# Causal multi-head attention followed by an expert-choice mixture of experts

A Trainium2 kernel in raw Bass, and a series of changes to it. Each change is traced through the code, then its result is given.

The first phase runs normalised causal attention over 16 batches of 256 tokens in units of four heads, with loops on the Pool, Scalar, Vector and Tensor engines that work on different units at once. The second phase picks 64 tokens per expert, gathers them with matmuls against 0/1 `pick` matrices, runs a two-layer Gelu network for eight experts, and scatters the results back into `x_all`. Operands of the precise products are split into a high and a low part, such as `w1_hi` and `w1_lo`, and multiplied in three matmuls. Two-slot buffers hold values in flight, and `put` reuses the first four rows of `w1_raw`. Within a phase, order between engines comes from counting semaphores that one instruction raises and another engine waits on.

## The inputs

The reference program's inputs, by name, type and shape:

~~~text
L0_attn_x: float32 [16, 256, 128]
L0_attn_Wq: float32 [128, 128]
L0_attn_Wk: float32 [128, 128]
L0_attn_Wv: float32 [128, 1024]
L0_attn_Wo: float32 [1024, 128]
L0_ffn_gate_w: float32 [128, 8]
L0_ffn_w1: float32 [8, 128, 512]
L0_ffn_w2: float32 [8, 512, 128]
~~~

## The kernel

This version passes the check below. Parts that the changes do not touch are left out, as marked.

~~~python
import numpy as np
import concourse.bass as bass
from concourse import mybir
from contextlib import ExitStack
F32 = mybir.dt.float32
F32R = mybir.dt.float32r
BF16 = mybir.dt.bfloat16
ALU = mybir.AluOpType
ACT = mybir.ActivationFunctionType
AX = mybir.AxisListType
P = 128
B, T, D = 16, 256, 128
TB = T // P
H, DK, DV = 16, 8, 64
HG = 4
G = H // HG
ROWS = P // HG
UNITS = B * G
E, FF = 8, 512
CAP = 2 * T // E
HC = FF // P
EPS = 1e-5
MASKED = -1e30
RING = 2
def has(index, n):
    return not isinstance(index, int) or 0 <= index < n
def await_count(engine, sem, count):
    if not isinstance(count, int) or count > 0:
        engine.wait_ge(sem, count)
def bcast(ap, axis, n):
    ap = ap.unsqueeze(axis)
    shape = list(ap.shape)
    shape[axis] = n
    return ap.broadcast_to(shape)
def f32(ap):
    return ap.bitcast(F32)
def block_kernel(nc, x, w_q, w_k, w_v, w_o, gate_w, w1, w2, out):
    x_tiles = x.rearrange("b (t p) d -> p (b t) d", p=P)
    out_tiles = out.rearrange("b (t p) d -> p (b t) d", p=P)
    with ExitStack() as ctx:
        def sb(name, shape, dt=F32, scope=ctx):
            return scope.enter_context(nc.sbuf_tensor(name, shape, dt))
        def sem(name, scope=ctx):
            return scope.enter_context(nc.semaphore(name))
# ... lines 45 to 56 left out
def attention(nc, x_tiles, w_q, w_k, w_v, w_o, gate_w, w1, w2,
              x_all, xg_hi, xg_lo, gate_logit, ident, w1_raw, w2_sb, experts_loaded):
    with ExitStack() as ctx:
        def sb(name, shape, dt=F32):
            return ctx.enter_context(nc.sbuf_tensor(name, shape, dt))
        def ps(name, shape):
            return ctx.enter_context(nc.psum_tensor(name, shape, F32))
        def sem(name):
            return ctx.enter_context(nc.semaphore(name))
# ... lines 66 to 164 left out
        XPART = B // 4
        def batches(engine, batch):
            for b in range(-2, 4):
                batch(b, b % 2)
            with engine.Fori(2, (B - 2) // 2) as pair:
                for k in range(2):
                    batch(pair * 2 + k, k)
            for b in range(B - 2, B + 3):
                batch(b, b % 2)
        block = ctx.enter_context(nc.Block())
        @block.sync
        def _(sp):
            sp.dma_start(x_all[:, 0:XPART * TB, :], x_tiles[:, 0:XPART * TB, :]).then_inc(x_loaded[0], 16)
            sp.dma_start(wqk_raw[:, 0, :], w_q).then_inc(wqk_loaded, 16)
            sp.dma_start(wqk_raw[:, 1, :], w_k).then_inc(wqk_loaded, 16)
            sp.dma_start(wv_raw[:, :], w_v).then_inc(wv_loaded, 16)
            sp.dma_start(wo_sb[:, :, :], w_o.rearrange("(c p) n -> p c n", p=P)).then_inc(wo_loaded, 16)
            sp.dma_start(gate_sb[:, :], gate_w).then_inc(wo_loaded, 16)
            for i in range(1, 4):
                part = slice(i * XPART * TB, (i + 1) * XPART * TB)
                sp.dma_start(x_all[:, part, :], x_tiles[:, part, :]).then_inc(x_loaded[i], 16)
            sp.dma_start(w1_raw[:, :, :], w1.rearrange("e c h -> c e h")).then_inc(experts_loaded, 16)
            sp.dma_start(w2_sb[:, :, :, :], w2.rearrange("e (k p) c -> p e k c", p=P)).then_inc(experts_loaded, 16)
        @block.gpsimd
        def _(pool):
            nc.gpsimd.memset(ident[:, :], 0.0).then_inc(consts, 1)
            nc.gpsimd.memset(ident_bf[:, :], 0.0).then_inc(consts, 1)
            nc.gpsimd.memset(causal[:, :], 0.0).then_inc(consts, 1)
            nc.gpsimd.memset(neg_half[:, :], -0.5)
            nc.gpsimd.memset(eps_sb[:, :], EPS).then_inc(consts, 1)
            pool.wait_ge(consts, 4)
            for m in (ident, ident_bf):
                nc.gpsimd.affine_select(out=m[:, :], in_=m[:, :], compare_op=ALU.not_equal, fill=1.0, base=0,
                                        pattern=[[-1, P]], channel_multiplier=1).then_inc(consts2, 1)
            nc.gpsimd.affine_select(out=causal[:, :], in_=causal[:, :], compare_op=ALU.is_ge, fill=MASKED,
                                    base=0, pattern=[[-1, P]], channel_multiplier=1).then_inc(consts2, 1)
            pool.wait_ge(lows_ready, 2)
            def batch(b, par):
                for j in range(G):
                    u, r = b * G + j, j % RING
                    if has(u, UNITS):
                        pool.wait_ge(inv0, u + 1)
                        await_count(pool, t_done, (u - 1) * 3)
                        nc.gpsimd.tensor_tensor(
                            probn[r][:, 0:HG * P].rearrange("p (i k) -> p i k", i=HG),
                            prob[r][:, 0:HG * P].rearrange("p (i k) -> p i k", i=HG),
                            bcast(inv[:, r, 0, :], 2, P), ALU.mult).then_inc(normed, 1)
                    if has(u + 2, UNITS):
                        pool.wait_ge(qk_ready, u + 3)
                        await_count(pool, s1_done, u + 1)
                        nc.gpsimd.tensor_tensor(k_diag[r][:, :, :], bcast(f32(kT[r][:, :]), 1, HG),
                                                bcast(own_block[:, :], 2, T), ALU.mult).then_inc(k_ready, 1)
                    if j == 3 and has(b + 2, B):
                        pool.wait_ge(stats1, b + 3)
                        nc.gpsimd.tensor_tensor(var1[:, :], mv1[:, :, 1], eps_sb[:, :], ALU.add).then_inc(var1_done, 1)
                        pool.wait_ge(var1_done, b + 3)
                        nc.gpsimd.tensor_tensor(rstd1[:, :], var1[:, :], neg_half[:, :], ALU.pow).then_inc(rstd1_done, 1)
                    if j == 0 and has(b - 2, B):
                        pool.wait_ge(stats2, b - 1)
                        nc.gpsimd.tensor_tensor(var2[:, :], mv2[:, :, 1], eps_sb[:, :], ALU.add).then_inc(var2_done, 1)
                        pool.wait_ge(var2_done, b - 1)
                        nc.gpsimd.tensor_tensor(rstd2[:, :], var2[:, :], neg_half[:, :], ALU.pow).then_inc(rstd2_done, 1)
                    if has(u, UNITS):
                        pool.wait_ge(inv1, u + 1)
                        nc.gpsimd.tensor_tensor(
                            probn[r][:, HG * P:].rearrange("p (i k) -> p i k", i=HG),
                            prob[r][:, HG * P:].rearrange("p (i k) -> p i k", i=HG),
                            bcast(inv[:, r, 1, :], 2, T), ALU.mult).then_inc(normed, 1)
            batches(pool, batch)
        @block.scalar
        def _(act):
            act.wait_ge(wqk_loaded, 32)
            for w in range(2):
                nc.scalar.activation(wqk_hi[:, w, :, :, :],
                                     bcast(wqk_raw[:, w, :].rearrange("p (h d) -> p h d", h=H), 2, 4),
                                     ACT.Copy, scale=(DK ** -0.5 if w == 0 else 1.0)).then_inc(w_hi, 1)
            act.wait_ge(wv_loaded, 16)
            nc.scalar.activation(wv_hi[:, :], wv_raw[:, :], ACT.Copy).then_inc(w_hi, 1)
            def exps(r, block_, scores, keys, first, done):
                for i in range(HG):
                    last = nc.scalar.activation(
                        prob[r][:, first + i * keys:first + (i + 1) * keys], scores[:, i, :], ACT.Exp,
                        bias=neg_max[:, r, block_, i:i + 1], accum_out=sums[:, r, block_, i:i + 1])
                last.then_inc(done, 1)
            def batch(b, par):
                for j in range(G):
                    u = b * G + j
                    r1, r2, rm = (j + 1) % RING, j % RING, (j + 1) % RING
                    if has(u + 2, UNITS):
                        act.wait_ge(qk_done, u + 3)
                        await_count(act, qk_ready, u + 1)
                        nc.scalar.activation(qk_hi[r2][:, :, :],
                                             misc_ps[(3 * j) % 2][:, :].rearrange("p (a t) -> p a t", a=2),
                                             ACT.Copy).then_inc(qk_hi_done, 1)
                    if has(u + 1, UNITS):
                        act.wait_ge(max0, u + 2)
                        await_count(act, normed, u * 2)
                        exps(r1, 0, s0_ps, P, 0, exp0)
                    if has(u - 1, UNITS):
                        act.wait_ge(t_done, (u - 1) * 3 + 1)
                        await_count(act, ctx_done, u - 2)
                        nc.scalar.activation(probT[rm][:, 0:512], t_ps[rm][:, :], ACT.Copy).then_inc(t_act, 1)
                    if j == 1 and has(b + 1, B):
                        act.wait_ge(xT_done, b + 2)
                        nc.scalar.activation(xT_hi[1 - par][:, :], misc_ps[(3 * j + 1) % 2][:, 0:T],
                                             ACT.Copy).then_inc(xT_hi_done, 1)
                    if has(u + 1, UNITS):
                        act.wait_ge(max1, u + 2)
                        exps(r1, 1, s1_ps, T, HG * P, exp1)
                    if has(u + 2, UNITS):
                        w, q = u + 2, (j + 2) % G
                        vb = par if j < 2 else 1 - par
                        act.wait_ge(v_done, w + 1)
                        await_count(act, ctx_done, w - q - G)
                        nc.scalar.activation(v_sb[vb][:, q % 2, (q // 2) * 512:(q // 2 + 1) * 512],
                                             misc_ps[(3 * j) % 2][:, :], ACT.Copy).then_inc(v_ready, 1)
                    if has(u - 1, UNITS):
                        act.wait_ge(t_done, (u - 1) * 3 + 2)
                        nc.scalar.activation(probT[rm][:, 512:1024], t_ps[1 - rm][:, :], ACT.Copy).then_inc(t_act, 1)
                    if j == 2 and has(b - 2, B):
                        act.wait_ge(xn2_ready, b - 1)
                        nc.scalar.activation(xg_hi[:, bass.ds((b - 2) * TB, TB), :], xn2[:, :, :],
                                             ACT.Copy).then_inc(xg_hi_done, 1)
            batches(act, batch)
        @block.vector
        def _(dve):
            nc.vector.memset(low_row[:, :, :, :, :], 0.0).then_inc(low_rows, 1)
            dve.wait_ge(low_rows, 1)
            nc.vector.memset(low_row[:, 0, :, 2:4, :], -1.0)
            nc.vector.memset(low_row[:, 1, :, 1, :], -1.0)
            nc.vector.memset(low_row[:, 1, :, 3, :], -1.0).then_inc(low_rows, 1)
            dve.wait_ge(low_rows, 2)
            dve.wait_ge(consts2, 3)
            nc.vector.tensor_tensor(low_diag[:, :, :], low_row[:, :, :, :, :].rearrange("p a i r d -> p a (i r d)"),
                                    bcast(ident[:, :], 1, 2), ALU.mult).then_inc(low_diags, 1)
            dve.wait_ge(low_diags, 1)
            nc.vector.tensor_reduce(out=minus_low[:, :], in_=low_diag[:, :, :], axis=AX.X,
                                    op=ALU.add).then_inc(lows_ready, 1)
            nc.vector.tensor_reduce(out=own_block[:, :], in_=ident[:, :].rearrange("p (i r) -> p i r", i=HG),
                                    axis=AX.X, op=ALU.add).then_inc(lows_ready, 1)
            dve.wait_ge(lows_ready, 1)
            dve.wait_ge(w_hi, 2)
            nc.vector.scalar_tensor_tensor(
                out=wqk_lo[:, 0, :, 0, :],
                in0=wqk_raw[:, 0, :].rearrange("p (h d) -> p h d", h=H), scalar=DK ** -0.5,
                in1=f32(wqk_hi[:, 0, :, 0, :]), op0=ALU.mult, op1=ALU.subtract).then_inc(w_lo, 1)
            nc.vector.tensor_tensor(wqk_lo[:, 1, :, 0, :], wqk_raw[:, 1, :].rearrange("p (h d) -> p h d", h=H),
                                    f32(wqk_hi[:, 1, :, 0, :]), ALU.subtract).then_inc(w_lo, 1)
            dve.wait_ge(w_lo, 2)
            for w in range(2):
                nc.vector.tensor_copy(wqk_lo[:, w, :, 1:4, :], bcast(f32(wqk_lo[:, w, :, 0, :]), 2, 3)).then_inc(w_lo, 1)
            dve.wait_ge(w_hi, 3)
            nc.vector.tensor_tensor(wv_lo[:, :], wv_raw[:, :], f32(wv_hi[:, :]), ALU.subtract).then_inc(w_lo, 1)
            def norm_stats(src, bn, mv, bn_done, bn_count, stats_done):
                nc.vector.memset(holds_wait[:, :], 0.0)
                for tb in range(TB):
                    last = nc.vector.bn_stats(bn[:, tb, :], src(tb))
                last.then_inc(bn_done, 1)
                dve.wait_ge(bn_done, bn_count)
                nc.vector.memset(holds_wait[:, :], 0.0)
                for tb in range(TB):
                    last = nc.vector.bn_aggr(mv[:, tb, :], bn[:, tb, :])
                last.then_inc(stats_done, 1)
            def norm(dst, src, mv, rstd, done):
                for tb in range(TB):
                    last = nc.vector.tensor_scalar(dst[:, tb, :], src(tb), mv[:, tb, 0:1], rstd[:, tb:tb + 1],
                                                   ALU.subtract, ALU.mult)
                last.then_inc(done, 1)
            def batch(b, par):
                for j in range(G):
                    u = b * G + j
                    r1, r2, rm = (j + 1) % RING, j % RING, (j + 1) % RING
                    if has(u + 2, UNITS):
# ... lines 338 to 345 left out
                        nc.vector.scalar_tensor_tensor(out=kT[r2][:, :], in0=f32(qk_hi[r2][:, 1, :]),
                                                       scalar=minus_low[:, 1:2], in1=qk_ps[:, 1, :],
                                                       op0=ALU.mult, op1=ALU.add).then_inc(qk_ready, 1)
                    if has(u + 1, UNITS):
                        dve.wait_ge(s1_done, u + 2)
# ... lines 351 to 357 left out
                    if j == 1 and has(b + 1, B):
                        dve.wait_ge(xT_hi_done, b + 2)
                        nc.vector.tensor_tensor(xT_lo[1 - par][:, :], extra[:, 0:T], f32(xT_hi[1 - par][:, :]),
                                                ALU.subtract).then_inc(xT_ready, 1)
                    if j == 2 and has(b - 2, B):
                        dve.wait_ge(x2T_done, b - 1)
                        await_count(dve, gate_done, b - 2)
                        nc.vector.tensor_copy(xn2T[:, :], extra[:, 0:T]).then_inc(x2T_ready, 1)
                    if j == 3 and has(b - 1, B):
                        tiles = bass.ds((b - 1) * TB, TB)
                        dve.wait_ge(wo_done, b)
                        nc.vector.tensor_tensor(x_all[:, tiles, :], extra[:, 0:T].rearrange("p (t d) -> p t d", t=TB),
                                                x_all[:, tiles, :], ALU.add).then_inc(x1_ready, 1)
                    if has(u + 1, UNITS):
                        dve.wait_ge(exp0, u + 2)
                        nc.vector.reciprocal(inv[:, r1, 0, :], sums[:, r1, 0, :]).then_inc(inv0, 1)
                    if has(u - 2, UNITS):
                        cb = par if j >= 2 else 1 - par
                        g = (j - 2) % G
                        dve.wait_ge(ctx_done, u - 1)
                        await_count(dve, wo_done, b - 1 if j >= 2 else b - 2)
                        nc.vector.tensor_copy(ctxT[cb][:, 2 * g:2 * g + 2, :], ctx_ps[:, :, :]).then_inc(ctx_ready, 1)
                    if j == 0 and has(b + 1, B):
# ... lines 381 to 392 left out
                    if j == 2 and has(b - 2, B):
                        dve.wait_ge(xg_hi_done, b - 1)
                        tiles = bass.ds((b - 2) * TB, TB)
                        nc.vector.tensor_tensor(xg_lo[:, tiles, :], xn2[:, :, :], f32(xg_hi[:, tiles, :]),
                                                ALU.subtract).then_inc(xg_lo_done, 1)
                    if j == 2 and has(b + 2, B):
                        if isinstance(b, int) and b == -2:
                            dve.wait_ge(x_loaded[0], 16)
                        if isinstance(b, int) and b == 2:
                            for i in range(1, 4):
                                dve.wait_ge(x_loaded[i], 16)
                        norm_stats(lambda tb: x_all[:, (b + 2) * TB + tb, :], bn6, mv1, bn1_done, b + 3, stats1)
                    if j == 3 and has(b - 1, B):
                        dve.wait_ge(x1_ready, b)
                        await_count(dve, rstd2_done, b - 1)
                        norm_stats(lambda tb: x_all[:, (b - 1) * TB + tb, :], bn6b, mv2, bn2_done, b, stats2)
                    if has(u - 1, UNITS):
                        dve.wait_ge(t_done, (u - 1) * 3 + 3)
                        await_count(dve, ctx_done, u - 2)
                        nc.vector.tensor_copy(probT[rm][:, 1024:1536], t_ps[rm][:, :]).then_inc(t_dve, 1)
                    if has(u + 1, UNITS):
                        dve.wait_ge(exp1, u + 2)
                        nc.vector.reciprocal(inv[:, r1, 1, :], sums[:, r1, 1, :]).then_inc(inv1, 1)
            batches(dve, batch)
        @block.tensor
        def _(pe):
            pe.wait_ge(consts2, 3)
            pe.wait_ge(w_hi, 3)
            pe.wait_ge(w_lo, 5)
            pe.wait_ge(wo_loaded, 32)
            def split_product(out_, w_h, w_l, x_h, x_l):
                nc.tensor.matmul(out_, w_h, x_h, start=True, stop=False)
                nc.tensor.matmul(out_, w_h, x_l, start=False, stop=False)
                return nc.tensor.matmul(out_, w_l, x_h, start=False, stop=True)
            def wo_product(to, context, tb):
                chunks = H * DV // P
                for c in range(chunks):
                    last = nc.tensor.matmul(to[:, tb * D:(tb + 1) * D], context[:, c, tb * P:(tb + 1) * P],
                                            wo_sb[:, c, :], start=(c == 0), stop=(c == chunks - 1))
                return last
            def batch(b, par):
                for j in range(G):
                    u = b * G + j
                    r1, r2, rm = (j + 1) % RING, j % RING, (j + 1) % RING
                    if has(u + 1, UNITS):
                        pe.wait_ge(k_ready, u + 2)
                        await_count(pe, exp1, u + 1)
                        for i in (0, 2):
                            nc.tensor.matmul(s1_ps[:, i:i + 2, :], qT[r1][:, P:T], k_diag[r1][:, i:i + 2, :],
                                             start=True, stop=False)
                            last = nc.tensor.matmul(s1_ps[:, i:i + 2, P:T], ident_bf[:, :], bcast(causal[:, :], 1, 2),
# ... lines 444 to 447 left out
                    if has(u - 1, UNITS):
# ... lines 449 to 452 left out
                        for f in range(2):
                            await_count(pe, *((t_act, w * 2) if f == 0 else (t_dve, w)))
                            t = t_ps[rm if f == 0 else 1 - rm][:, :].rearrange("p (i q) -> p i q", i=2)
                            for i in range(2):
# ... lines 457 to 499 left out
                    if has(u + 3, UNITS):
# ... lines 501 to 503 left out
                        qk_ps = misc_ps[(3 * j + 1) % 2]
                        pe.wait_ge(xT_ready, b + 1 if j < 1 else b + 2)
                        await_count(pe, *[(gate_ready, b - 2), (xT_ready, b + 2 if has(b + 1, B) else B), (x2T_ready, b - 1),
                                          (x1_ready, b)][j])
                        for a in range(2):
# ... lines 509 to 538 left out
def experts(nc, out_tiles, x_all, xg_hi, xg_lo, gate_logit, ident, w1_raw, w2_sb, experts_loaded):
    with ExitStack() as ctx:
        def sb(name, shape, dt=F32):
            return ctx.enter_context(nc.sbuf_tensor(name, shape, dt))
        def ps(name, shape):
            return ctx.enter_context(nc.psum_tensor(name, shape, F32))
        def sem(name):
            return ctx.enter_context(nc.semaphore(name))
        TILES = B * TB
        EP = E // 2
        QB = 4
        STEPS = range(-4, B + 6)
# ... lines 551 to 558 left out
        left = sb("left", [P, T])
        top8 = sb("top8", [P, CAP // 8, 8])
        taken = sb("taken", [P, T])
        zeros = sb("zeros", [P, T])
        running = sb("running", [P, T])
        slot_of = sb("slot_of", [P, T])
        slotT = sb("slotT", [P, TB, B, E])
        slot_no = sb("slot_no", [P, CAP])
        pick = [sb(f"pick{r}", [P, TB, E * CAP], F32R) for r in range(RING)]
        xin_hi = [sb(f"xin_hi{r}", [P, E, QB, CAP], F32R) for r in range(RING)]
        xin_lo = [sb(f"xin_lo{r}", [P, E, QB, CAP], F32R) for r in range(RING)]
        hT = [sb(f"hT{r}", [P, 2, HC, QB * CAP]) for r in range(RING)]
        y_sb = [sb(f"y_sb{r}", [P, QB, EP, D]) for r in range(RING)]
        put = [w1_raw[:, r * TB:(r + 1) * TB, :] for r in range(RING)]
        putT = [sb(f"putT{r}", [P, EP, T]) for r in range(RING)]
        pick_hi_ps = ps("pick_hi_ps", [P, E, CAP])
        pick_lo_ps = ps("pick_lo_ps", [P, E, CAP])
        h_ps = [ps(f"h_ps{r}", [P, 2, QB * CAP]) for r in range(RING)]
        y_ps = ps("y_ps", [P, QB, D])
        putT_ps = ps("putT_ps", [P, EP, T])
        out_ps = ps("out_ps", [P, TB, D])
        def picked_ps(b):
            if b < QB and b % 2:
                turned = putT_ps[:, :, :].rearrange("p (a e) (s t) -> p a (e s) t", a=2, s=T // CAP)
                return turned[:, 0, :, :], turned[:, 1, :, :]
            return pick_hi_ps[:, :, :], pick_lo_ps[:, :, :]
        def picked_before(b):
            return b - 1 if b < QB else b
        numbered = sem("numbered")
        route = sem("route")
        weight_done = sem("weight_done")
        probsT_done = sem("probsT_done")
        rounds = sem("rounds")
        slots_done = sem("slots_done")
        slotT_done = sem("slotT_done")
        slotT_ready = sem("slotT_ready")
        w1_hi_done = sem("w1_hi_done")
        w1_ready = sem("w1_ready")
        pick_ready = sem("pick_ready")
        pick_done = sem("pick_done")
        xin_hi_ready = sem("xin_hi_ready")
        xin_lo_ready = sem("xin_lo_ready")
        h_done = sem("h_done")
        h_ready = sem("h_ready")
# ... lines 603 to 610 left out
        block = ctx.enter_context(nc.Block())
        @block.sync
        def _(sp):
            with sp.Fori(0, B) as b:
                sp.wait_ge(out_ready, b + 1)
                sp.dma_start(out_tiles[:, bass.ds(b * TB, TB), :], x_all[:, bass.ds(b * TB, TB), :]).then_inc(stored, 16)
            sp.wait_ge(stored, 16 * B)
        @block.gpsimd
        def _(pool):
            nc.gpsimd.iota(slot_no[:, :], pattern=[[1, CAP]], base=1, channel_multiplier=0,
                           allow_small_or_imprecise_dtypes=True).then_inc(numbered, 1)
            nc.gpsimd.memset(zeros[:, :], 0.0).then_inc(numbered, 1)
            pool.wait_ge(experts_loaded, 32)
            for ep in range(EP):
                pair = slice(2 * ep, 2 * ep + 2)
                pool.wait_ge(w1_hi_done, ep + 1)
                nc.gpsimd.tensor_tensor(w1_lo[:, pair, :], w1_raw[:, pair, :], f32(w1_hi[:, pair, :]),
                                        ALU.subtract).then_inc(w1_ready, 1)
        @block.scalar
        def _(act):
            act.wait_ge(route, 2)
            nc.scalar.activation(weight[:, :, :], shifted[:, :, :], ACT.Exp).then_inc(weight_done, 1)
            act.wait_ge(experts_loaded, 32)
            for ep in range(EP):
                pair = slice(2 * ep, 2 * ep + 2)
                nc.scalar.activation(w1_hi[:, pair, :], w1_raw[:, pair, :], ACT.Copy).then_inc(w1_hi_done, 1)
            for n in STEPS:
                b = n + 4
                if has(b, B):
                    act.wait_ge(pick_done, b + 1)
                    await_count(act, h_done, (b // QB - 1) * 16)
                    nc.scalar.activation(xin_hi[b // QB % RING][:, :, b % QB, :], picked_ps(b)[0],
                                         ACT.Copy).then_inc(xin_hi_ready, 1)
                if has(n, B):
                    await_count(act, y_done, n - 1)
                    for k in range(4):
                        act.wait_ge(h_done, 4 * n + k + 1)
                        nc.scalar.activation(hT[n % RING][:, k // 2, 2 * (k % 2):2 * (k % 2) + 2, :],
                                             h_ps[k % 2][:, :, :], ACT.Gelu).then_inc(h_ready, 1)
                b = n - 5
                if has(b, B):
                    act.wait_ge(putT_done, b + 1)
                    await_count(act, out_done, b - 1)
                    nc.scalar.activation(putT[b % RING][:, :, :], putT_ps[:, :, :], ACT.Copy).then_inc(putT_ready, 1)
        @block.vector
        def _(dve):
            nc.vector.tensor_reduce(out=neg_top[:, :], in_=gate_logit[:, :, :], axis=AX.X, op=ALU.max,
                                    negate=True).then_inc(route, 1)
            dve.wait_ge(route, 1)
            nc.vector.tensor_tensor(shifted[:, :, :], gate_logit[:, :, :], bcast(neg_top[:, :], 2, E),
                                    ALU.add).then_inc(route, 1)
            dve.wait_ge(weight_done, 1)
            nc.vector.tensor_reduce(out=total[:, :], in_=weight[:, :, :], axis=AX.X, op=ALU.add).then_inc(route, 1)
            dve.wait_ge(route, 3)
            nc.vector.reciprocal(inv_total[:, :], total[:, :]).then_inc(route, 1)
# ... lines 666 to 673 left out
            for k in range(CAP // 8):
# ... lines 675 to 677 left out
                nc.vector.match_replace(out=left[:, :], in_to_replace=top8[:, k, :], in_values=left[:, :],
                                        imm_value=-1.0).then_inc(rounds, 1)
            dve.wait_ge(rounds, 2 * (CAP // 8) + 1)
            nc.vector.tensor_scalar(taken[:, :], left[:, :], 0.0, None, ALU.is_lt).then_inc(slots_done, 1)
            dve.wait_ge(slots_done, 1)
            dve.wait_ge(numbered, 2)
            nc.vector.tensor_tensor_scan(running[:, :], taken[:, :], zeros[:, :], 0.0, ALU.add, ALU.add).then_inc(slots_done, 1)
            dve.wait_ge(slots_done, 2)
            nc.vector.tensor_tensor(slot_of[:, :], running[:, :], taken[:, :], ALU.mult).then_inc(slots_done, 1)
# ... lines 687 to 690 left out
            def picks(b):
                if has(b, B):
                    await_count(dve, pick_done, b - 1)
                    for tb in range(TB):
                        last = nc.vector.tensor_tensor(
                            pick[b % RING][:, tb, :].rearrange("p (e s) -> p e s", e=E),
                            bcast(slot_no[:, :], 1, E), bcast(slotT[:, tb, b, :], 2, CAP), ALU.is_equal)
                    last.then_inc(pick_ready, 1)
            picks(0)
            for n in STEPS:
                picks(n + 5)
                b = n + 4
                if has(b, B):
                    dve.wait_ge(pick_done, b + 1)
                    await_count(dve, h_done, (b // QB - 1) * 16)
                    nc.vector.tensor_copy(xin_lo[b // QB % RING][:, :, b % QB, :], picked_ps(b)[1]).then_inc(xin_lo_ready, 1)
                m = n - 1
                if has(m, B):
                    dve.wait_ge(y_done, m + 1)
                    await_count(dve, out_done, (m // QB - 1) * QB)
                    nc.vector.tensor_copy(y_sb[m // QB % RING][:, :, m % EP, :], y_ps[:, :, :]).then_inc(y_ready, 1)
                b = n - 4
                if has(b, B):
                    if b == 0:
                        dve.wait_ge(w1_ready, EP)
                        dve.wait_ge(w1_hi_done, EP)
                    await_count(dve, putT_done, b - 1)
                    for tb in range(TB):
                        for e in range(E):
                            last = nc.vector.tensor_scalar(
                                put[b % RING][:, tb, e * CAP:(e + 1) * CAP], slot_no[:, :],
                                slotT[:, tb, b, e:e + 1], probs[:, tb, b, e:e + 1], ALU.is_equal, ALU.mult)
                    last.then_inc(put_ready, 1)
                b = n - 6
                if has(b, B):
                    dve.wait_ge(out_done, b + 1)
                    nc.vector.tensor_tensor(x_all[:, b * TB:(b + 1) * TB, :], out_ps[:, :, :],
                                            x_all[:, b * TB:(b + 1) * TB, :], ALU.add).then_inc(out_ready, 1)
        @block.tensor
        def _(pe):
            pe.wait_ge(route, 5)
            for tb in range(TB):
                last = nc.tensor.transpose(h_ps[0][:, 0, tb * P:(tb + 1) * P], probs[:, tb, :, :].rearrange("p b e -> p (b e)"), ident[:, :])
            last.then_inc(probsT_done, 1)
            pe.wait_ge(slots_done, 3)
            for tb in range(TB):
                last = nc.tensor.transpose(h_ps[1][:, 0, tb * P:(tb + 1) * P], slot_of[:, tb * P:(tb + 1) * P], ident[:, :])
            last.then_inc(slotT_done, 1)
            pe.wait_ge(slotT_ready, 1)
            for n in STEPS:
                b = n + 4
                if has(b, B):
                    pe.wait_ge(pick_ready, b + 1)
                    await_count(pe, xin_hi_ready, picked_before(b))
                    await_count(pe, xin_lo_ready, picked_before(b))
                    for part, to in zip((xg_hi, xg_lo), picked_ps(b)):
                        for tb in range(TB):
                            last = nc.tensor.matmul(to, part[:, b * TB + tb, :], pick[b % RING][:, tb, :],
                                                    start=(tb == 0), stop=(tb == TB - 1))
                    last.then_inc(pick_done, 1)
                if has(n, B):
                    if n < EP:
                        pe.wait_ge(w1_ready, n + 1)
                    quarter = n // QB
                    pe.wait_ge(xin_hi_ready, (quarter + 1) * QB)
                    pe.wait_ge(xin_lo_ready, (quarter + 1) * QB)
                    for k in range(4):
                        e = 2 * (n % EP) + k // 2
                        await_count(pe, h_ready, 4 * n + k - 1)
                        for c in range(2):
                            hidden = slice((2 * (k % 2) + c) * P, (2 * (k % 2) + c + 1) * P)
                            xh = xin_hi[quarter % RING][:, e, :, :].rearrange("p b s -> p (b s)")
                            xl = xin_lo[quarter % RING][:, e, :, :].rearrange("p b s -> p (b s)")
                            to = h_ps[k % 2][:, c, :]
                            nc.tensor.matmul(to, w1_hi[:, e, hidden], xh, start=True, stop=False)
                            nc.tensor.matmul(to, w1_hi[:, e, hidden], xl, start=False, stop=False)
                            last = nc.tensor.matmul(to, w1_lo[:, e, hidden], xh, start=False, stop=True)
                        last.then_inc(h_done, 1)
                m = n - 1
                if has(m, B):
                    pe.wait_ge(h_ready, 4 * (m + 1))
                    await_count(pe, y_ready, m)
                    for q in range(QB):
                        for c in range(HC):
                            for half in range(2):
                                last = nc.tensor.matmul(y_ps[half * CAP:(half + 1) * CAP, q, :],
                                                        hT[m % RING][:, half, c, q * CAP:(q + 1) * CAP],
                                                        w2_sb[:, 2 * (m % EP) + half, c, :],
# ... lines 779 to 790 left out
                if has(b, B):
                    pe.wait_ge(putT_ready, b + 1)
                    pe.wait_ge(y_ready, (b // QB + 1) * EP)
                    await_count(pe, out_ready, b)
                    for tb in range(TB):
# ... lines 796 to 800 left out
INPUTS = ["L0_attn_x", "L0_attn_Wq", "L0_attn_Wk", "L0_attn_Wv", "L0_attn_Wo",
          "L0_ffn_gate_w", "L0_ffn_w1", "L0_ffn_w2"]
def kernel(**inputs):
# ... lines 804 to 807 left out
    for name in INPUTS:
        a = np.ascontiguousarray(inputs[name])
        arrays[f"in_{name}"] = a
        aps.append(nc.dram_tensor(f"in_{name}", a.shape, mybir.dt.from_np(a.dtype), kind="ExternalInput").ap())
    result = nc.dram_tensor("out_0", [B, T, D], F32, kind="ExternalOutput").ap()
# ... lines 813 to 816 left out
~~~

## The check

Each version is built for the chip and then run in the instruction-level simulator with its race detector on. The run must end, and the outputs must be finite and agree with the reference within bounds. A version can fail by a data race (a PSUM bank conflict among them), a semaphore race, a deadlock, NaN or inf, wrong values, a read of memory that it has not written, or a refusal by the build. The simulator fills memory that was never written with NaN and refuses most reads of bytes that still belong to an earlier tile.

## Change 1, to the kernel above

~~~diff
--- before.py
+++ after.py
@@ -620,26 +620,18 @@
             nc.gpsimd.iota(slot_no[:, :], pattern=[[1, CAP]], base=1, channel_multiplier=0,
                            allow_small_or_imprecise_dtypes=True).then_inc(numbered, 1)
             nc.gpsimd.memset(zeros[:, :], 0.0).then_inc(numbered, 1)
-            pool.wait_ge(experts_loaded, 32)
-            for ep in range(EP):
-                pair = slice(2 * ep, 2 * ep + 2)
-                pool.wait_ge(w1_hi_done, ep + 1)
-                nc.gpsimd.tensor_tensor(w1_lo[:, pair, :], w1_raw[:, pair, :], f32(w1_hi[:, pair, :]),
-                                        ALU.subtract).then_inc(w1_ready, 1)
         @block.scalar
         def _(act):
             act.wait_ge(route, 2)
             nc.scalar.activation(weight[:, :, :], shifted[:, :, :], ACT.Exp).then_inc(weight_done, 1)
             act.wait_ge(experts_loaded, 32)
-            for ep in range(EP):
-                pair = slice(2 * ep, 2 * ep + 2)
-                nc.scalar.activation(w1_hi[:, pair, :], w1_raw[:, pair, :], ACT.Copy).then_inc(w1_hi_done, 1)
+            nc.scalar.activation(w1_hi[:, :, :], w1_raw[:, :, :], ACT.Copy).then_inc(w1_hi_done, 1)
             for n in STEPS:
                 b = n + 4
                 if has(b, B):
                     act.wait_ge(pick_done, b + 1)
                     await_count(act, h_done, (b // QB - 1) * 16)
-                    nc.scalar.activation(xin_hi[b // QB % RING][:, :, b % QB, :], picked_ps(b)[0],
+                    nc.scalar.activation(xin_hi[b // QB % RING][:, :, b % QB, :], pick_hi_ps[:, :, :],
                                          ACT.Copy).then_inc(xin_hi_ready, 1)
                 if has(n, B):
                     await_count(act, y_done, n - 1)
@@ -703,7 +695,10 @@
                 if has(b, B):
                     dve.wait_ge(pick_done, b + 1)
                     await_count(dve, h_done, (b // QB - 1) * 16)
-                    nc.vector.tensor_copy(xin_lo[b // QB % RING][:, :, b % QB, :], picked_ps(b)[1]).then_inc(xin_lo_ready, 1)
+                    nc.vector.tensor_copy(xin_lo[b // QB % RING][:, :, b % QB, :], pick_lo_ps[:, :, :]).then_inc(xin_lo_ready, 1)
+                if n == -4:
+                    dve.wait_ge(w1_hi_done, 1)
+                    nc.vector.tensor_tensor(w1_lo[:, :, :], w1_raw[:, :, :], f32(w1_hi[:, :, :]), ALU.subtract).then_inc(w1_ready, 1)
                 m = n - 1
                 if has(m, B):
                     dve.wait_ge(y_done, m + 1)
@@ -712,8 +707,7 @@
                 b = n - 4
                 if has(b, B):
                     if b == 0:
-                        dve.wait_ge(w1_ready, EP)
-                        dve.wait_ge(w1_hi_done, EP)
+                        dve.wait_ge(w1_ready, 1)
                     await_count(dve, putT_done, b - 1)
                     for tb in range(TB):
                         for e in range(E):
@@ -741,16 +735,16 @@
                 b = n + 4
                 if has(b, B):
                     pe.wait_ge(pick_ready, b + 1)
-                    await_count(pe, xin_hi_ready, picked_before(b))
-                    await_count(pe, xin_lo_ready, picked_before(b))
-                    for part, to in zip((xg_hi, xg_lo), picked_ps(b)):
+                    await_count(pe, xin_hi_ready, b)
+                    await_count(pe, xin_lo_ready, b)
+                    for part, to in ((xg_hi, pick_hi_ps), (xg_lo, pick_lo_ps)):
                         for tb in range(TB):
-                            last = nc.tensor.matmul(to, part[:, b * TB + tb, :], pick[b % RING][:, tb, :],
+                            last = nc.tensor.matmul(to[:, :, :], part[:, b * TB + tb, :], pick[b % RING][:, tb, :],
                                                     start=(tb == 0), stop=(tb == TB - 1))
                     last.then_inc(pick_done, 1)
                 if has(n, B):
-                    if n < EP:
-                        pe.wait_ge(w1_ready, n + 1)
+                    if n == 0:
+                        pe.wait_ge(w1_ready, 1)
                     quarter = n // QB
                     pe.wait_ge(xin_hi_ready, (quarter + 1) * QB)
                     pe.wait_ge(xin_lo_ready, (quarter + 1) * QB)
~~~

The change splits w1 in one Scalar copy and one Vector subtraction in place of four paired steps on Scalar and Pool, and sends every pick into `pick_hi_ps` and `pick_lo_ps`. Two things are to be checked: whether both reads of `w1_raw` finish before `put` overwrites it, and whether each batch's pick matmuls start only after the previous batch's copies out of `pick_hi_ps` and `pick_lo_ps`.

Scalar waits for `experts_loaded` at 32 and reads all of `w1_raw` in one copy into `w1_hi`, ahead of its step loop, which brings `w1_hi_done` to 1. Vector waits for that 1 at `n == -4`, and its subtraction brings `w1_ready` to 1. `put` aliases rows 0 to 3 of `w1_raw`; Vector first writes it at `b == 0`, where `n` is 4, after `dve.wait_ge(w1_ready, 1)`. That count implies the subtraction and, through `w1_hi_done`, the Scalar copy, so both reads are over. The Tensor engine's wait for 1 at `n == 0` covers all eight experts, because one instruction writes the whole of `w1_lo`.

The pick matmuls of batch `b` wait for `xin_hi_ready` and `xin_lo_ready` at `b`. Scalar adds one per copy out of `pick_hi_ps`, and Vector adds one per copy out of `pick_lo_ps`. A count of `b` therefore means that batches 0 to b - 1 have left both tiles. Batch 0's copies wait for `pick_done` at 1, which batch 0's matmuls supply, so no circle forms.

Verdict: it passes the check.

Result: the version passed the check.

## Change 2, on top of change 1

~~~diff
--- before.py
+++ after.py
@@ -191,14 +191,18 @@
             nc.gpsimd.memset(ident_bf[:, :], 0.0).then_inc(consts, 1)
             nc.gpsimd.memset(causal[:, :], 0.0).then_inc(consts, 1)
             nc.gpsimd.memset(neg_half[:, :], -0.5)
+            nc.gpsimd.memset(own_block[:, :], 0.0)
             nc.gpsimd.memset(eps_sb[:, :], EPS).then_inc(consts, 1)
             pool.wait_ge(consts, 4)
+            for i in range(HG):
+                last = nc.gpsimd.memset(own_block[i * ROWS:(i + 1) * ROWS, i:i + 1], 1.0)
+            last.then_inc(consts2, 1)
             for m in (ident, ident_bf):
                 nc.gpsimd.affine_select(out=m[:, :], in_=m[:, :], compare_op=ALU.not_equal, fill=1.0, base=0,
                                         pattern=[[-1, P]], channel_multiplier=1).then_inc(consts2, 1)
             nc.gpsimd.affine_select(out=causal[:, :], in_=causal[:, :], compare_op=ALU.is_ge, fill=MASKED,
                                     base=0, pattern=[[-1, P]], channel_multiplier=1).then_inc(consts2, 1)
-            pool.wait_ge(lows_ready, 2)
+            pool.wait_ge(consts2, 4)
             def batch(b, par):
                 for j in range(G):
                     u, r = b * G + j, j % RING
@@ -294,14 +298,12 @@
             nc.vector.memset(low_row[:, 1, :, 1, :], -1.0)
             nc.vector.memset(low_row[:, 1, :, 3, :], -1.0).then_inc(low_rows, 1)
             dve.wait_ge(low_rows, 2)
-            dve.wait_ge(consts2, 3)
+            dve.wait_ge(consts2, 4)
             nc.vector.tensor_tensor(low_diag[:, :, :], low_row[:, :, :, :, :].rearrange("p a i r d -> p a (i r d)"),
                                     bcast(ident[:, :], 1, 2), ALU.mult).then_inc(low_diags, 1)
             dve.wait_ge(low_diags, 1)
             nc.vector.tensor_reduce(out=minus_low[:, :], in_=low_diag[:, :, :], axis=AX.X,
                                     op=ALU.add).then_inc(lows_ready, 1)
-            nc.vector.tensor_reduce(out=own_block[:, :], in_=ident[:, :].rearrange("p (i r) -> p i r", i=HG),
-                                    axis=AX.X, op=ALU.add).then_inc(lows_ready, 1)
             dve.wait_ge(lows_ready, 1)
             dve.wait_ge(w_hi, 2)
             nc.vector.scalar_tensor_tensor(
@@ -416,7 +418,7 @@
             batches(dve, batch)
         @block.tensor
         def _(pe):
-            pe.wait_ge(consts2, 3)
+            pe.wait_ge(consts2, 4)
             pe.wait_ge(w_hi, 3)
             pe.wait_ge(w_lo, 5)
             pe.wait_ge(wo_loaded, 32)
@@ -577,13 +579,6 @@
         y_ps = ps("y_ps", [P, QB, D])
         putT_ps = ps("putT_ps", [P, EP, T])
         out_ps = ps("out_ps", [P, TB, D])
-        def picked_ps(b):
-            if b < QB and b % 2:
-                turned = putT_ps[:, :, :].rearrange("p (a e) (s t) -> p a (e s) t", a=2, s=T // CAP)
-                return turned[:, 0, :, :], turned[:, 1, :, :]
-            return pick_hi_ps[:, :, :], pick_lo_ps[:, :, :]
-        def picked_before(b):
-            return b - 1 if b < QB else b
         numbered = sem("numbered")
         route = sem("route")
         weight_done = sem("weight_done")
~~~

The change builds `own_block` with Pool memsets instead of a Vector reduction, raises the `consts2` waits to 4, and removes two unused helper functions. Two things are to be checked: whether the zero fill of `own_block` precedes its ones and both precede the first `k_diag` product, and whether every remaining wait on `consts2` and `lows_ready` asks for a count that is reached and covers what it guards.

The zero fill of `own_block` stands before the `eps_sb` memset, whose increment brings `consts` to 4. Each Q7 core takes instructions in strict order, so the zeros are in place when `pool.wait_ge(consts, 4)` passes. The ones and three selects bring `consts2` to 4, which Pool awaits before its first `k_diag`. The `consts2` waits ask for 4, and the one remaining `lows_ready` increment meets Vector's wait for 1. Both places hold.

The fault lies between the ones and the first `affine_select`. `ROWS` is 32, so the memset for `i` = 1 starts at partition 32 and fills two cores' lanes; counted from that start, core 0 has its first 16 partitions, 32-47. The `affine_select` on `ident` spans 128 partitions, and there core 2 writes 32-47. The Trainium skill's "GPSIMD Engine Reference" states that a core starts the next Pool instruction once its own share is done. No wait separates the two, so core 2 can start while core 0 is still writing. Two cores then write the same 16 partitions at once, a race although the tensors differ.

Verdict: it fails with a data race.

Result: the version failed with a data race.

~~~text
RaceCondition: Serialization hazard (Pool instruction with Q7 core 0 writing SBUF partitions 32-47 then Pool instruction with Q7 core 2 writing SBUF partitions 32-47): the earlier instruction is Pool instruction #12 and engine Pool is only synchronized with Pool instructions through #10 when the current instruction issues; two Q7 cores both reading, or both writing, the same 16 SBUF partitions at the same time can corrupt data and hang the Pool engine (seen on trn2 hardware). Make the Pool engine wait for the earlier instruction's completion before it issues the current one.
Earlier instruction:
I-73 :  PL Memset out=[dt.float32@own_block_set+129:[[4, 32], [1, 1]]] mode=Const constant=1065353216 
Current instruction:
[cut]
~~~

## Change 3, on top of change 1

~~~diff
--- before.py
+++ after.py
@@ -198,7 +198,6 @@
                                         pattern=[[-1, P]], channel_multiplier=1).then_inc(consts2, 1)
             nc.gpsimd.affine_select(out=causal[:, :], in_=causal[:, :], compare_op=ALU.is_ge, fill=MASKED,
                                     base=0, pattern=[[-1, P]], channel_multiplier=1).then_inc(consts2, 1)
-            pool.wait_ge(lows_ready, 2)
             def batch(b, par):
                 for j in range(G):
                     u, r = b * G + j, j % RING
@@ -577,13 +576,6 @@
         y_ps = ps("y_ps", [P, QB, D])
         putT_ps = ps("putT_ps", [P, EP, T])
         out_ps = ps("out_ps", [P, TB, D])
-        def picked_ps(b):
-            if b < QB and b % 2:
-                turned = putT_ps[:, :, :].rearrange("p (a e) (s t) -> p a (e s) t", a=2, s=T // CAP)
-                return turned[:, 0, :, :], turned[:, 1, :, :]
-            return pick_hi_ps[:, :, :], pick_lo_ps[:, :, :]
-        def picked_before(b):
-            return b - 1 if b < QB else b
         numbered = sem("numbered")
         route = sem("route")
         weight_done = sem("weight_done")
~~~

The change removes Pool's wait on `lows_ready` ahead of its batch loop and deletes the functions `picked_ps` and `picked_before`. Two things are to be checked: whether Pool's first `k_diag` product is still ordered after the Vector reduction that writes `own_block`, and whether no remaining code calls `picked_ps` or `picked_before`.

Pool's first product into `k_diag` comes at `u + 2` = 0, behind `pool.wait_ge(qk_ready, u + 3)`, which asks for 1. Vector raises `qk_ready` with its `scalar_tensor_tensor` into `kT`, inside its batch loop. The reduction into `own_block` stands ahead of that loop. The Trainium skill's "PSUM — Partial Sum Buffer" states that VectorE's queue is strict FIFO, so a `qk_ready` of 1 places the reduction before Pool's read. The other write that `lows_ready` counts, `minus_low`, is used by Vector in the `kT` line, after its own `dve.wait_ge(lows_ready, 1)`. Pool's `var1` and `rstd1` steps read `eps_sb` and `neg_half`, which `pool.wait_ge(consts, 4)` covers.

In the version it starts from, Scalar copies `pick_hi_ps[:, :, :]` and Vector copies `pick_lo_ps[:, :, :]`. The pick matmuls iterate over `((xg_hi, pick_hi_ps), (xg_lo, pick_lo_ps))` and wait for `xin_hi_ready` and `xin_lo_ready` at `b`. The sites that need a pick tile or a count name it directly, so deleting the two definitions leaves the emitted instructions as they were.

Verdict: it passes the check.

Result: the version passed the check.
